# Attention and feed-forward stage: both heads of a pair processed together, four row/column groups in the FFN, and re-planned PSUM and SBUF pools

A Trainium2 kernel in Tile, reviewed for correctness before it was run.

## The reference

~~~python
import numpy as np
import jax
import jax.numpy as jnp
def _softmax(x, axis=-1):
    return jax.nn.softmax(x, axis=axis)
def _gelu(x):
    return jax.nn.gelu(x, approximate=True)
def _silu(x):
    return jax.nn.silu(x)
def _sigmoid(x):
    return jax.nn.sigmoid(x)
def _layernorm(x, axis=-1, eps=1e-5):
    m = jnp.mean(x, axis=axis, keepdims=True)
    v = jnp.var(x, axis=axis, keepdims=True)
    return (x - m) / jnp.sqrt(v + eps)
def _scatter_add(tgt, idx, src, axis=0):
    return tgt.at[idx].add(src)
def _segment_sum(src, seg, n):
    return jax.ops.segment_sum(src, seg, n)
kernel_name = 'mk_conv_attn_hybrid_d2_conv_nchw384_bd3b13'
def setup_inputs(seed: int = 0):
    np.random.seed(seed)
    _w = jnp.asarray
    def _rec_inputs():
        import jax
        import jax.numpy as jnp
        _gk = jax.random.key(seed)
        x = -0.0005963 + 1.001 * jax.random.normal(jax.random.fold_in(_gk, 1), (8, 384, 32, 32), jnp.float32)
        return x
    x = _rec_inputs()
    def _L0_conv_setup():
        import jax, jax.numpy as jnp
        import numpy as np
        D_STATE = 16
        D_CONV = 4
        def rmsnorm(x, w, eps=1e-06):
            return x * jax.lax.rsqrt(jnp.mean(x * x, axis=-1, keepdims=True) + eps) * w
        def silu(x):
            return x * jax.nn.sigmoid(x)
        def mamba(x, in_proj_w, conv1d_w, conv1d_b, x_proj_w, dt_proj_w, dt_proj_b, A_log, D_param, out_proj_w):
            B, L, C = x.shape
            dt_rank = dt_proj_w.shape[1]
            xz = jnp.einsum('blc,ec->ble', x, in_proj_w)
            u, z = jnp.split(xz, 2, axis=-1)
            uc = jax.lax.conv_general_dilated(u.transpose(0, 2, 1), conv1d_w[:, None, :], (1,), [(D_CONV - 1, 0)], dimension_numbers=('NCH', 'OIH', 'NCH'), feature_group_count=C)
            u = silu((uc + conv1d_b[None, :, None]).transpose(0, 2, 1))
            x_dbl = jnp.einsum('blc,ec->ble', u, x_proj_w)
            dt, Bm, Cm = jnp.split(x_dbl, [dt_rank, dt_rank + D_STATE], axis=-1)
            delta = jax.nn.softplus(jnp.einsum('blr,dr->bld', dt, dt_proj_w) + dt_proj_b)
            A = -jnp.exp(A_log)
            deltaA = jnp.exp(delta[..., None] * A)
            deltaBu = (delta * u)[..., None] * Bm[:, :, None, :]
            def step(h, inp):
                dA, dBu, c = inp
                h = dA * h + dBu
                return (h, jnp.einsum('bdn,bn->bd', h, c))
            h0 = jnp.zeros((B, C, D_STATE), x.dtype)
            _, ys = jax.lax.scan(step, h0, (deltaA.transpose(1, 0, 2, 3), deltaBu.transpose(1, 0, 2, 3), Cm.transpose(1, 0, 2)))
            y = ys.transpose(1, 0, 2) + u * D_param
            y = y * silu(z)
            return jnp.einsum('bld,od->blo', y, out_proj_w)
        key = jax.random.key(seed)
        ks = jax.random.split(key, 10)
        B, C, H, W = (8, 384, 32, 32)
        dt_rank = 24
        s = 0.02
        f32 = jnp.float32
        return {'x': jax.random.normal(ks[0], (B, C, H, W), f32), 'norm_w': jnp.ones((C,), f32), 'in_proj_w': jax.random.normal(ks[1], (2 * C, C), f32) * s, 'conv1d_w': jax.random.normal(ks[2], (C, D_CONV), f32) * 0.2, 'conv1d_b': jnp.zeros((C,), f32), 'x_proj_w': jax.random.normal(ks[3], (dt_rank + 2 * D_STATE, C), f32) * s, 'dt_proj_w': jax.random.normal(ks[4], (C, dt_rank), f32) * 0.1, 'dt_proj_b': jax.random.uniform(ks[5], (C,), f32, -4.0, -2.0), 'A_log': jnp.log(jnp.tile(jnp.arange(1, D_STATE + 1, dtype=f32), (C, 1))), 'D_param': jnp.ones((C,), f32), 'out_proj_w': jax.random.normal(ks[6], (C, C), f32) * s, 'scale_mod': jnp.full((1,), 0.25, f32), 'dw_w': jax.random.normal(ks[7], (C, 3, 3), f32) * 0.1, 'dw_b': jnp.zeros((C,), f32), 'res_scale': jnp.full((1,), 0.5, f32)}
    _L0_conv_all = _L0_conv_setup()
    _L0_conv_in = {k: v for k, v in _L0_conv_all.items() if k in ('norm_w', 'in_proj_w', 'conv1d_w', 'conv1d_b', 'x_proj_w', 'dt_proj_w', 'dt_proj_b', 'A_log', 'D_param', 'out_proj_w', 'scale_mod', 'dw_w', 'dw_b', 'res_scale', )}
    del _L0_conv_all
    def _L1_attn_setup():
        import jax, jax.numpy as jnp
        import numpy as np
        B, T, C = (4, 2048, 384)
        NUM_HEADS, HEAD_SIZE = (6, 64)
        key = jax.random.key(seed)
        ks = jax.random.split(key, 6)
        s = 1.0 / np.sqrt(C)
        return {'x': jax.random.normal(ks[0], (B, T, C), dtype=jnp.float32), 'Wq': jax.random.normal(ks[1], (C, NUM_HEADS * HEAD_SIZE), dtype=jnp.float32) * s, 'bq': jnp.zeros((NUM_HEADS * HEAD_SIZE,), dtype=jnp.float32), 'Wk': jax.random.normal(ks[2], (C, NUM_HEADS * HEAD_SIZE), dtype=jnp.float32) * s, 'bk': jnp.zeros((NUM_HEADS * HEAD_SIZE,), dtype=jnp.float32), 'Wv': jax.random.normal(ks[3], (C, NUM_HEADS * HEAD_SIZE), dtype=jnp.float32) * s, 'bv': jnp.zeros((NUM_HEADS * HEAD_SIZE,), dtype=jnp.float32), 'Wo': jax.random.normal(ks[4], (NUM_HEADS * HEAD_SIZE, C), dtype=jnp.float32) * s, 'bo': jnp.zeros((C,), dtype=jnp.float32)}
    _L1_attn_all = _L1_attn_setup()
    _L1_attn_in = {k: v for k, v in _L1_attn_all.items() if k in ('Wq', 'bq', 'Wk', 'bk', 'Wv', 'bv', 'Wo', 'bo', )}
    del _L1_attn_all
    def _L1_ffn_setup():
        import jax, jax.numpy as jnp
        import numpy as np
        D_MODEL = 384
        D_FF = 1536
        key = jax.random.key(seed)
        k_x, k1, k2, k3, k4 = jax.random.split(key, 5)
        std = 0.02
        return {'x': jax.random.normal(k_x, (16, 2048, D_MODEL), dtype=jnp.float32), 'c_fc_1': std * jax.random.normal(k1, (1536, 32), dtype=jnp.float32), 'c_fc_2': std * jax.random.normal(k2, (1, 12), dtype=jnp.float32), 'c_proj_1': std * jax.random.normal(k3, (32, 1536), dtype=jnp.float32), 'c_proj_2': std * jax.random.normal(k4, (12, 1), dtype=jnp.float32)}
    _L1_ffn_all = _L1_ffn_setup()
    _L1_ffn_in = {k: v for k, v in _L1_ffn_all.items() if k in ('c_fc_1', 'c_fc_2', 'c_proj_1', 'c_proj_2', )}
    del _L1_ffn_all
    return {
        "x": x,
        "L0_conv_norm_w": _L0_conv_in["norm_w"],
        "L0_conv_in_proj_w": _L0_conv_in["in_proj_w"],
        "L0_conv_conv1d_w": _L0_conv_in["conv1d_w"],
        "L0_conv_conv1d_b": _L0_conv_in["conv1d_b"],
        "L0_conv_x_proj_w": _L0_conv_in["x_proj_w"],
        "L0_conv_dt_proj_w": _L0_conv_in["dt_proj_w"],
        "L0_conv_dt_proj_b": _L0_conv_in["dt_proj_b"],
        "L0_conv_A_log": _L0_conv_in["A_log"],
        "L0_conv_D_param": _L0_conv_in["D_param"],
        "L0_conv_out_proj_w": _L0_conv_in["out_proj_w"],
        "L0_conv_scale_mod": _L0_conv_in["scale_mod"],
        "L0_conv_dw_w": _L0_conv_in["dw_w"],
        "L0_conv_dw_b": _L0_conv_in["dw_b"],
        "L0_conv_res_scale": _L0_conv_in["res_scale"],
        "L1_attn_Wq": _L1_attn_in["Wq"],
        "L1_attn_bq": _L1_attn_in["bq"],
        "L1_attn_Wk": _L1_attn_in["Wk"],
        "L1_attn_bk": _L1_attn_in["bk"],
        "L1_attn_Wv": _L1_attn_in["Wv"],
        "L1_attn_bv": _L1_attn_in["bv"],
        "L1_attn_Wo": _L1_attn_in["Wo"],
        "L1_attn_bo": _L1_attn_in["bo"],
        "L1_ffn_c_fc_1": _L1_ffn_in["c_fc_1"],
        "L1_ffn_c_fc_2": _L1_ffn_in["c_fc_2"],
        "L1_ffn_c_proj_1": _L1_ffn_in["c_proj_1"],
        "L1_ffn_c_proj_2": _L1_ffn_in["c_proj_2"],
    }
def reference(x, L0_conv_norm_w, L0_conv_in_proj_w, L0_conv_conv1d_w, L0_conv_conv1d_b, L0_conv_x_proj_w, L0_conv_dt_proj_w, L0_conv_dt_proj_b, L0_conv_A_log, L0_conv_D_param, L0_conv_out_proj_w, L0_conv_scale_mod, L0_conv_dw_w, L0_conv_dw_b, L0_conv_res_scale, L1_attn_Wq, L1_attn_bq, L1_attn_Wk, L1_attn_bk, L1_attn_Wv, L1_attn_bv, L1_attn_Wo, L1_attn_bo, L1_ffn_c_fc_1, L1_ffn_c_fc_2, L1_ffn_c_proj_1, L1_ffn_c_proj_2):
    import jax
    import jax.numpy as jnp
    def _L0_conv_ref(x, norm_w, in_proj_w, conv1d_w, conv1d_b, x_proj_w, dt_proj_w, dt_proj_b, A_log, D_param, out_proj_w, scale_mod, dw_w, dw_b, res_scale):
        import jax, jax.numpy as jnp
        import numpy as np
        D_STATE = 16
        D_CONV = 4
        def rmsnorm(x, w, eps=1e-06):
            return x * jax.lax.rsqrt(jnp.mean(x * x, axis=-1, keepdims=True) + eps) * w
        def silu(x):
            return x * jax.nn.sigmoid(x)
        def mamba(x, in_proj_w, conv1d_w, conv1d_b, x_proj_w, dt_proj_w, dt_proj_b, A_log, D_param, out_proj_w):
            B, L, C = x.shape
            dt_rank = dt_proj_w.shape[1]
            xz = jnp.einsum('blc,ec->ble', x, in_proj_w)
            u, z = jnp.split(xz, 2, axis=-1)
            uc = jax.lax.conv_general_dilated(u.transpose(0, 2, 1), conv1d_w[:, None, :], (1,), [(D_CONV - 1, 0)], dimension_numbers=('NCH', 'OIH', 'NCH'), feature_group_count=C)
            u = silu((uc + conv1d_b[None, :, None]).transpose(0, 2, 1))
            x_dbl = jnp.einsum('blc,ec->ble', u, x_proj_w)
            dt, Bm, Cm = jnp.split(x_dbl, [dt_rank, dt_rank + D_STATE], axis=-1)
            delta = jax.nn.softplus(jnp.einsum('blr,dr->bld', dt, dt_proj_w) + dt_proj_b)
            A = -jnp.exp(A_log)
            deltaA = jnp.exp(delta[..., None] * A)
            deltaBu = (delta * u)[..., None] * Bm[:, :, None, :]
            def step(h, inp):
                dA, dBu, c = inp
                h = dA * h + dBu
                return (h, jnp.einsum('bdn,bn->bd', h, c))
            h0 = jnp.zeros((B, C, D_STATE), x.dtype)
            _, ys = jax.lax.scan(step, h0, (deltaA.transpose(1, 0, 2, 3), deltaBu.transpose(1, 0, 2, 3), Cm.transpose(1, 0, 2)))
            y = ys.transpose(1, 0, 2) + u * D_param
            y = y * silu(z)
            return jnp.einsum('bld,od->blo', y, out_proj_w)
        B, C, H, W = x.shape
        x_cl = x.transpose(0, 2, 3, 1)
        xn_cl = rmsnorm(x_cl, norm_w)
        x_norm = xn_cl.transpose(0, 3, 1, 2)
        x_flat = xn_cl.reshape(B, H * W, C)
        mparams = (in_proj_w, conv1d_w, conv1d_b, x_proj_w, dt_proj_w, dt_proj_b, A_log, D_param, out_proj_w)
        fwd = mamba(x_flat, *mparams)
        bwd = jnp.flip(mamba(jnp.flip(x_flat, axis=1), *mparams), axis=1)
        g = (fwd + bwd) * scale_mod
        global_feat = g.reshape(B, H, W, C).transpose(0, 3, 1, 2)
        conv = jax.lax.conv_general_dilated(x_norm, dw_w[:, None, :, :], (1, 1), [(1, 1), (1, 1)], dimension_numbers=('NCHW', 'OIHW', 'NCHW'), feature_group_count=C)
        local_feat = jax.nn.sigmoid(conv + dw_b[None, :, None, None]) * x_norm
        return x + res_scale * (global_feat + local_feat)
    def _L1_attn_ref(x, Wq, bq, Wk, bk, Wv, bv, Wo, bo):
        import jax, jax.numpy as jnp
        import numpy as np
        B, T, C = (4, 2048, 384)
        NUM_HEADS, HEAD_SIZE = (6, 64)
        b, t, c = x.shape
        h, d = (NUM_HEADS, HEAD_SIZE)
        q = (x @ Wq + bq).reshape(b, t, h, d)
        k = (x @ Wk + bk).reshape(b, t, h, d)
        v = (x @ Wv + bv).reshape(b, t, h, d)
        scores = jnp.einsum('bthd,bshd->bhts', q, k) / jnp.sqrt(jnp.float32(d))
        causal = jnp.tril(jnp.ones((t, t), dtype=bool))
        scores = jnp.where(causal, scores, -jnp.inf)
        weights = jax.nn.softmax(scores, axis=-1)
        ctx = jnp.einsum('bhts,bshd->bthd', weights, v).reshape(b, t, h * d)
        return ctx @ Wo + bo
    def _L1_ffn_ref(x, c_fc_1, c_fc_2, c_proj_1, c_proj_2):
        import jax, jax.numpy as jnp
        import numpy as np
        D_MODEL = 384
        D_FF = 1536
        w_fc = jnp.kron(c_fc_1, c_fc_2)
        w_proj = jnp.kron(c_proj_1, c_proj_2)
        h = x @ w_fc.T
        h = jax.nn.gelu(h, approximate=False)
        out = h @ w_proj.T
        return out
    def _gn(v, G=32, eps=1e-5):
        B_, C_, H_, W_ = v.shape
        g = v.reshape(B_, G, C_ // G, H_, W_)
        m = jnp.mean(g, axis=(2, 3, 4), keepdims=True)
        s = jnp.var(g, axis=(2, 3, 4), keepdims=True)
        return ((g - m) / jnp.sqrt(s + eps)).reshape(v.shape)
    def _ln_c(v, eps=1e-6):
        m = jnp.mean(v, axis=1, keepdims=True)
        s = jnp.var(v, axis=1, keepdims=True)
        return (v - m) / jnp.sqrt(s + eps)
    def _ln_t(v, eps=1e-5):
        m = jnp.mean(v, axis=-1, keepdims=True)
        s = jnp.var(v, axis=-1, keepdims=True)
        return (v - m) / jnp.sqrt(s + eps)
    def _to_tokens(v):
        B_, C_, H_, W_ = v.shape
        return v.reshape(B_, C_, H_ * W_).transpose(0, 2, 1)
    def _from_tokens(t, like):
        B_, C_, H_, W_ = like.shape
        return t.transpose(0, 2, 1).reshape(B_, C_, H_, W_)
    x = _L0_conv_ref(x, L0_conv_norm_w, L0_conv_in_proj_w, L0_conv_conv1d_w, L0_conv_conv1d_b, L0_conv_x_proj_w, L0_conv_dt_proj_w, L0_conv_dt_proj_b, L0_conv_A_log, L0_conv_D_param, L0_conv_out_proj_w, L0_conv_scale_mod, L0_conv_dw_w, L0_conv_dw_b, L0_conv_res_scale)
    t = _to_tokens(x)
    t = t + _L1_attn_ref(_ln_t(t), L1_attn_Wq, L1_attn_bq, L1_attn_Wk, L1_attn_bk, L1_attn_Wv, L1_attn_bv, L1_attn_Wo, L1_attn_bo)
    t = t + _L1_ffn_ref(_ln_t(t), L1_ffn_c_fc_1, L1_ffn_c_fc_2, L1_ffn_c_proj_1, L1_ffn_c_proj_2)
    x = _from_tokens(t, x)
    return x
_drawn_inputs = setup_inputs
def setup_inputs(seed=0):
    import zlib
    import numpy as np
    out = dict(_drawn_inputs(seed))
    spreads = {'L0_conv_norm_w': (1.0, 0.2),
     'L0_conv_conv1d_b': (0.0, 0.1),
     'L0_conv_D_param': (1.0, 0.2),
     'L0_conv_dw_b': (0.0, 0.1),
     'L1_attn_bq': (0.0, 0.1),
     'L1_attn_bk': (0.0, 0.1),
     'L1_attn_bv': (0.0, 0.1),
     'L1_attn_bo': (0.0, 0.1)}
    factors = {}
    for name, (base, spread) in spreads.items():
        noise = np.random.default_rng([zlib.crc32(name.encode()), seed]).standard_normal(out[name].shape)
        drawn = base * np.exp(spread * noise) if base else spread * noise
        out[name] = jnp.asarray(drawn.astype(out[name].dtype))
    for name, factor in factors.items():
        out[name] = (out[name] * factor).astype(out[name].dtype)
    return out
~~~

## The kernel before

This version passed the check below.

~~~python
from contextlib import ExitStack
import concourse.bass as bass
import concourse.tile as tile
from concourse import mybir
from concourse._compat import with_exitstack
from concourse.masks import make_causal_mask, make_identity
F32 = mybir.dt.float32
AF = mybir.ActivationFunctionType
ALU = mybir.AluOpType
AX = mybir.AxisListType
PSUM = bass.MemoryType.PSUM
DRAM = bass.MemoryType.DRAM
P = 128
B, C, H, W = 8, 384, 32, 32
L = H * W
CT = C // P
HALF = 512
NH = L // HALF
RH = HALF // W
NS = 16
RANK = 24
NG = 2
XD = RANK + 2 * NS
HEADS, HD = 6, 64
FF = 1536
FT = FF // P
KI, KO = 32, 12
COLS = {}
_n = 0
for _name, _w in (
    ("norm_w", 1), ("conv1d_b", 1), ("dt_b", 1), ("D", 1), ("dw_b", 1),
    ("bq", 1), ("bk", 1), ("bo", 1), ("fc2", 1),
    ("conv1d_w", 4), ("dw_w", 9), ("A_log", NS),
):
    COLS[_name] = (_n, _w)
    _n += _w
NCOL = _n
@with_exitstack
def conv_attn_hybrid_kernel(
    ctx: ExitStack,
    tc: tile.TileContext,
    x: bass.AP,
    chan: bass.AP,
    in_wT: bass.AP,
    xp_wT: bass.AP,
    dt_wT: bass.AP,
    out_wT: bass.AP,
    scale_mod: bass.AP,
    res_scale: bass.AP,
    Wq: bass.AP,
    Wk: bass.AP,
    Wv: bass.AP,
    bv: bass.AP,
    Wo: bass.AP,
    fc1T: bass.AP,
    proj1T: bass.AP,
    proj2: bass.AP,
    out: bass.AP,
):
    nc = tc.nc
    const = ctx.enter_context(tc.tile_pool(name="const", bufs=1))
    dram = ctx.enter_context(tc.tile_pool(name="dram", bufs=1, space=DRAM))
    ident = const.tile([P, P], F32, name="ident")
    make_identity(nc, ident)
    ones = const.tile([P, P], F32, name="ones")
    nc.gpsimd.memset(ones, 1.0)
    eps6 = const.tile([P, 1], F32, name="eps6")
    nc.gpsimd.memset(eps6, 1e-6)
    eps5 = const.tile([P, 1], F32, name="eps5")
    nc.gpsimd.memset(eps5, 1e-5)
    cv = const.tile([P, CT, NCOL], F32, name="cv")
    nc.sync.dma_start(cv, chan.rearrange("(c p) k -> p c k", p=P))
    def col(name, c, k=0):
        i = COLS[name][0] + k
        return cv[:, c, i : i + 1]
    x1d = [dram.tile([C, L], F32, name=f"x1d_{b}", tag=f"x1d_{b}") for b in range(B)]
    def mm(out_, lhsT, rhs, first, last):
        nc.tensor.matmul(out_, lhsT=lhsT, rhs=rhs, start=first, stop=last)
    def rsqrt_mean(dst, ssum, eps):
        nc.scalar.activation(dst, ssum, AF.Ln, bias=eps, scale=1.0 / C)
        nc.scalar.activation(dst, dst, AF.Exp, scale=-0.5)
    with ExitStack() as s0:
        w0 = s0.enter_context(tc.tile_pool(name="w0", bufs=1))
        big = s0.enter_context(tc.tile_pool(name="big", bufs=1))
        unit = s0.enter_context(tc.tile_pool(name="unit", bufs=2))
        tmp = s0.enter_context(tc.tile_pool(name="tmp", bufs=4))
        scan = s0.enter_context(tc.tile_pool(name="scan", bufs=3))
        dsc = s0.enter_context(tc.tile_pool(name="dsc", bufs=3, space=DRAM))
        psm = s0.enter_context(tc.tile_pool(name="psm", bufs=5, space=PSUM))
        psy = s0.enter_context(tc.tile_pool(name="psy", bufs=1, space=PSUM))
        w_in = w0.tile([P, CT, 2 * C], F32, name="w_in")
        nc.sync.dma_start(w_in, in_wT.rearrange("(c p) e -> p c e", p=P))
        w_xp = w0.tile([P, CT, XD], F32, name="w_xp")
        nc.sync.dma_start(w_xp, xp_wT.rearrange("(c p) e -> p c e", p=P))
        w_dt = w0.tile([RANK, C], F32, name="w_dt")
        nc.sync.dma_start(w_dt, dt_wT)
        w_out = w0.tile([P, CT, C], F32, name="w_out")
        nc.sync.dma_start(w_out, out_wT.rearrange("(c p) e -> p c e", p=P))
        res = w0.tile([P, 1], F32, name="res")
        nc.sync.dma_start(res, res_scale.partition_broadcast(P))
        rsm = w0.tile([P, 1], F32, name="rsm")
        nc.sync.dma_start(rsm, scale_mod.partition_broadcast(P))
        nc.vector.tensor_mul(rsm, rsm, res)
        nA = w0.tile([P, CT, NS], F32, name="nA")
        a0 = COLS["A_log"][0]
        nc.scalar.activation(nA, cv[:, :, a0 : a0 + NS], AF.Exp)
        nc.vector.tensor_scalar_mul(nA, nA, -1.0)
        dg1 = w0.tile([P, CT, 4, P], F32, name="dg1")
        dg2 = w0.tile([P, CT, 9, P], F32, name="dg2")
        for c in range(CT):
            for k in range(4):
                nc.vector.tensor_scalar_mul(dg1[:, c, k, :], ident, col("conv1d_w", c, k))
            for k in range(9):
                nc.gpsimd.tensor_scalar_mul(dg2[:, c, k, :], ident, col("dw_w", c, k))
        def t2k(name):
            return tmp.tile([P, HALF], F32, tag="t2k", name=name)
        def t6k(name):
            return tmp.tile([P, CT, HALF], F32, tag="t6k", name=name, bufs=3)
        def ps(name, rows=P):
            return psm.tile([rows, HALF], F32, tag="m", name=name)
        def rows(t, c, hf, dy=0, dx=0):
            return t[:, c, 1 + hf * RH + dy : 1 + hf * RH + dy + RH, 1 + dx : 1 + dx + W]
        def grid(t):
            return t.rearrange("p (r w) -> p r w", w=W)
        def prepare(b, xp, ur):
            nc.gpsimd.memset(xp[:, :, 0 : H + 2 : H + 1, :], 0.0)
            nc.gpsimd.memset(xp[:, :, 1 : H + 1, 0 : W + 2 : W + 1], 0.0)
            nc.gpsimd.memset(ur[:, :, 0:3], 0.0)
            nc.gpsimd.memset(ur[:, :, L + 3 : L + 6], 0.0)
            xb = x[b].rearrange("(c p) h w -> p c (h w)", p=P)
            for hf in range(NH):
                xt = t6k(f"xt_{b}_{hf}")
                nc.sync.dma_start(xt, xb[:, :, hf * HALF : (hf + 1) * HALF])
                pss = ps(f"pss_{b}_{hf}")
                for c in range(CT):
                    sq = t2k(f"sq_{b}_{hf}_{c}")
                    nc.gpsimd.tensor_mul(sq, xt[:, c, :], xt[:, c, :])
                    mm(pss, ones, sq, c == 0, c == CT - 1)
                yield
                rs = t2k(f"rs_{b}_{hf}")
                rsqrt_mean(rs, pss, eps6)
                for c in range(CT):
                    nc.vector.scalar_tensor_tensor(
                        rows(xp, c, hf), grid(xt[:, c, :]), col("norm_w", c), grid(rs),
                        ALU.mult, ALU.mult,
                    )
                yield
                for m in range(CT):
                    pu = ps(f"pu_{b}_{hf}_{m}")
                    for c in range(CT):
                        mm(grid(pu), w_in[:, c, m * P : (m + 1) * P], rows(xp, c, hf), c == 0, c == CT - 1)
                    nc.scalar.copy(ur[:, m, 3 + hf * HALF : 3 + (hf + 1) * HALF], pu)
                    yield
        def unit_tiles(b, d, hf):
            n = f"{b}_{d}_{hf}"
            u = unit.tile([P, CT, HALF], F32, tag="u", name=f"u_{n}")
            de = unit.tile([P, CT, HALF], F32, tag="de", name=f"de_{n}")
            du = unit.tile([P, CT, HALF], F32, tag="du", name=f"du_{n}")
            bcd = dsc.tile([2 * NS, HALF], F32, tag="bcd", name=f"bcd_{n}")
            return u, de, du, bcd
        def unit_inputs(b, d, hf, ur, tiles):
            n = f"{b}_{d}_{hf}"
            u, de, du, bcd = tiles
            xd = unit.tile([XD, HALF], F32, tag="xd", name=f"xd_{n}")
            for c in range(CT):
                pc = ps(f"pc_{n}_{c}")
                for k in range(4):
                    o = hf * HALF + (k if d == 0 else 6 - k)
                    mm(pc, dg1[:, c, k, :], ur[:, c, o : o + HALF], k == 0, k == 3)
                nc.scalar.activation(u[:, c, :], pc, AF.Identity, bias=col("conv1d_b", c))
                yield
            nc.scalar.activation(u, u, AF.Silu)
            yield
            px = ps(f"px_{n}", XD)
            for c in range(CT):
                mm(px, w_xp[:, c, :], u[:, c, :], c == 0, c == CT - 1)
            nc.vector.tensor_copy(xd, px)
            nc.sync.dma_start(bcd, xd[RANK:XD, :])
            yield
            e = t6k(f"e_{n}")
            for c in range(CT):
                pd = ps(f"pd_{n}_{c}")
                mm(pd, w_dt[:, c * P : (c + 1) * P], xd[0:RANK, :], True, True)
                nc.scalar.activation(e[:, c, :], pd, AF.Abs, bias=col("dt_b", c))
                nc.vector.tensor_scalar(de[:, c, :], pd, col("dt_b", c), 0.0, ALU.add, ALU.max)
            yield
            nc.scalar.activation(e, e, AF.Exp, scale=-1.0)
            ln = t6k(f"ln_{n}")
            nc.scalar.activation(ln, e, AF.Ln, bias=ones[:, 0:1])
            nc.vector.tensor_scalar(du, e, 1.0, 1.0, ALU.add, ALU.subtract)
            nc.gpsimd.tensor_sub(du, e, du)
            yield
            nc.gpsimd.tensor_add(de, de, du)
            nc.vector.tensor_add(de, de, ln)
            nc.vector.tensor_mul(du, de, u)
            yield
        def selective_scan(b, d, hf, first, inputs, state, ysb, step):
            n = f"{b}_{d}_{hf}"
            u, de, du, bcd = inputs
            rev = slice(None, None, -1) if d else slice(None)
            end = 0 if d else HALF - 1
            src = bcd.rearrange("(a n) t -> a n t", a=2)
            py = [psy.tile([P, HALF], F32, tag=f"y{c}", name=f"py_{n}_{c}") for c in range(CT)]
            for g in range(NS // NG):
                bc = scan.tile([P, 2, NG, HALF], F32, tag="bc", name=f"bc_{n}_{g}")
                nc.sync.dma_start(bc, src[:, g * NG : (g + 1) * NG, :].partition_broadcast(P))
                for c in range(CT):
                    dA = scan.tile([P, NG, HALF], F32, tag="dA", name=f"dA_{n}_{g}_{c}")
                    h = scan.tile([P, NG, HALF], F32, tag="h", name=f"h_{n}_{g}_{c}", bufs=4)
                    for j in range(NG):
                        s = g * NG + j
                        nc.scalar.activation(dA[:, j, :], de[:, c, :], AF.Exp, scale=nA[:, c, s : s + 1])
                    nc.gpsimd.tensor_mul(
                        h, du[:, c, :].unsqueeze(1).to_broadcast([P, NG, HALF]), bc[:, 0]
                    )
                    for j in range(NG):
                        s = g * NG + j
                        nc.vector.tensor_tensor_scan(
                            h[:, j, rev], dA[:, j, rev], h[:, j, rev],
                            0.0 if first else state[:, c, s : s + 1],
                            ALU.mult, ALU.add,
                        )
                    if first:
                        nc.scalar.copy(
                            state[:, c, g * NG : (g + 1) * NG],
                            h[:, :, end : end + 1].rearrange("p n o -> p (n o)"),
                        )
                    nc.vector.tensor_mul(h, h, bc[:, 1])
                    if c == 0:
                        nc.gpsimd.tensor_add(h[:, 0, :], h[:, 0, :], h[:, 1, :])
                        mm(py[c], ident, h[:, 0, :], g == 0, g == NS // NG - 1)
                    else:
                        mm(py[c], ident, h[:, 0, :], g == 0, False)
                        mm(py[c], ident, h[:, 1, :], False, g == NS // NG - 1)
                    step()
            for c in range(CT):
                if d == 0:
                    nc.vector.scalar_tensor_tensor(
                        ysb[:, c, :], u[:, c, :], col("D", c), py[c], ALU.mult, ALU.add
                    )
                else:
                    yb = t2k(f"yb_{n}_{c}")
                    nc.vector.scalar_tensor_tensor(yb, u[:, c, :], col("D", c), py[c], ALU.mult, ALU.add)
                    nc.gpsimd.tensor_add(ysb[:, c, :], ysb[:, c, :], yb)
        def close(b, hf, xp, ysb):
            n = f"{b}_{hf}"
            z = t6k(f"z_{n}")
            for m in range(CT):
                pz = ps(f"pz_{n}_{m}")
                for c in range(CT):
                    mm(grid(pz), w_in[:, c, C + m * P : C + (m + 1) * P], rows(xp, c, hf), c == 0, c == CT - 1)
                nc.scalar.copy(z[:, m, :], pz)
                yield
            nc.scalar.activation(z, z, AF.Silu)
            nc.vector.tensor_mul(ysb, ysb, z)
            lf = t6k(f"lf_{n}")
            for m in range(CT):
                pw = ps(f"pw_{n}_{m}")
                for k in range(9):
                    mm(grid(pw), dg2[:, m, k, :], rows(xp, m, hf, k // 3 - 1, k % 3 - 1), k == 0, k == 8)
                    if k % 3 == 2:
                        yield
                nc.scalar.activation(lf[:, m, :], pw, AF.Identity, bias=col("dw_b", m))
            nc.scalar.activation(lf, lf, AF.Sigmoid)
            yield
            for m in range(CT):
                xr = t2k(f"xr_{n}_{m}")
                nc.sync.dma_start(
                    xr, x[b, m * P : (m + 1) * P].rearrange("p h w -> p (h w)")[:, hf * HALF : (hf + 1) * HALF]
                )
                nc.vector.tensor_mul(grid(lf[:, m, :]), grid(lf[:, m, :]), rows(xp, m, hf))
                nc.vector.scalar_tensor_tensor(xr, lf[:, m, :], res, xr, ALU.mult, ALU.add)
                pg = ps(f"pg_{n}_{m}")
                for c in range(CT):
                    mm(pg, w_out[:, c, m * P : (m + 1) * P], ysb[:, c, :], c == 0, c == CT - 1)
                nc.vector.scalar_tensor_tensor(xr, pg, rsm, xr, ALU.mult, ALU.add)
                nc.sync.dma_start(x1d[b][m * P : (m + 1) * P, hf * HALF : (hf + 1) * HALF], xr)
                yield
        def image_tiles(b):
            xp = big.tile([P, CT, H + 2, W + 2], F32, tag="xp", name=f"xp_{b}", bufs=2)
            ur = big.tile([P, CT, L + 6], F32, tag="ur", name=f"ur_{b}")
            return xp, ur
        n_prepare, n_unit, n_close = 10, 8, 16
        n_steps = NS // NG * CT
        class Beside:
            def __init__(self):
                self.gens, self.total, self.done, self.steps = [], 0, 0, 0
            def add(self, gen, n):
                self.gens.append(gen)
                self.total += n
            def one(self):
                while self.gens:
                    try:
                        next(self.gens[0])
                        return
                    except StopIteration:
                        self.gens.pop(0)
            def step(self):
                self.steps += 1
                while self.done * n_steps < self.total * self.steps:
                    self.one()
                    self.done += 1
            def finish(self):
                while self.gens:
                    self.one()
        order = [(b, d, hf) for b in range(B) for d, hf in ((0, 0), (0, 1), (1, 1), (1, 0))]
        image = image_tiles(0)
        nxt = unit_tiles(*order[0])
        beside = Beside()
        beside.add(prepare(0, *image), n_prepare)
        beside.add(unit_inputs(*order[0], image[1], nxt), n_unit)
        beside.finish()
        waiting = None
        for i, (b, d, hf) in enumerate(order):
            cur = nxt
            beside = Beside()
            if waiting is not None:
                beside.add(waiting, n_close)
                waiting = None
            if i % 4 == 0:
                xp = image[0]
                ysb = [
                    big.tile([P, CT, HALF], F32, tag="ysb", name=f"ysb_{b}_{k}", bufs=2) for k in range(NH)
                ]
            if i % 2 == 0:
                state = unit.tile([P, CT, NS], F32, tag="state", name=f"state_{b}_{d}")
            if i + 1 < len(order):
                if i % 4 == 3:
                    image = image_tiles(b + 1)
                    beside.add(prepare(b + 1, *image), n_prepare)
                nxt = unit_tiles(*order[i + 1])
                beside.add(unit_inputs(*order[i + 1], image[1], nxt), n_unit)
            selective_scan(b, d, hf, i % 2 == 0, cur, state, ysb[hf], beside.step)
            beside.finish()
            if d == 1:
                waiting = close(b, hf, xp, ysb[hf])
        for _ in waiting:
            pass
    w1 = ctx.enter_context(tc.tile_pool(name="w1", bufs=1))
    tok = ctx.enter_context(tc.tile_pool(name="tok", bufs=2))
    att = ctx.enter_context(tc.tile_pool(name="att", bufs=2))
    sm = ctx.enter_context(tc.tile_pool(name="sm", bufs=6))
    pss_ = ctx.enter_context(tc.tile_pool(name="pss", bufs=2, space=PSUM))
    pst_ = ctx.enter_context(tc.tile_pool(name="pst", bufs=2, space=PSUM))
    psc_ = ctx.enter_context(tc.tile_pool(name="psc", bufs=2, space=PSUM))
    wts = {}
    for name, src in (("q", Wq), ("k", Wk), ("v", Wv), ("o", Wo)):
        wts[name] = w1.tile([P, CT, C], F32, name=f"w_{name}")
        nc.sync.dma_start(wts[name], src.rearrange("(c p) e -> p c e", p=P))
    bvb = w1.tile([P, C], F32, name="bvb")
    nc.sync.dma_start(bvb, bv.partition_broadcast(P))
    w_fc1 = w1.tile([KI, FF], F32, name="w_fc1")
    nc.sync.dma_start(w_fc1, fc1T)
    w_p1 = w1.tile([P, FT, KI], F32, name="w_p1")
    nc.sync.dma_start(w_p1, proj1T.rearrange("(f p) i -> p f i", p=P))
    neg = w1.tile([P, P], F32, name="neg")
    make_causal_mask(nc, neg, mask_val=-1e30)
    kr1 = w1.tile([P, CT, KI], F32, name="kr1")
    for c in range(CT):
        nc.vector.tensor_scalar_mul(kr1[:, c, :], ones[:, 0:KI], col("fc2", c))
    kr2 = w1.tile([KI, C], F32, name="kr2")
    nc.sync.dma_start(kr2, proj2.partition_broadcast(KI))
    nc.gpsimd.affine_select(
        kr1, kr1, pattern=[[P, CT], [-KO, KI]], compare_op=ALU.is_ge, fill=0.0, base=0, channel_multiplier=1
    )
    nc.gpsimd.affine_select(
        kr1, kr1, pattern=[[-P, CT], [KO, KI]], compare_op=ALU.is_ge, fill=0.0, base=KO - 1, channel_multiplier=-1
    )
    nc.gpsimd.affine_select(
        kr2, kr2, pattern=[[1, C]], compare_op=ALU.is_ge, fill=0.0, base=0, channel_multiplier=-KO
    )
    nc.gpsimd.affine_select(
        kr2, kr2, pattern=[[-1, C]], compare_op=ALU.is_ge, fill=0.0, base=KO - 1, channel_multiplier=KO
    )
    def wide(name, rows=P):
        return pss_.tile([rows, L], F32, tag="s", name=name)
    def halves():
        return [slice(hf * HALF, (hf + 1) * HALF) for hf in range(NH)]
    def layernorm(dst, src, n):
        pm = wide(f"pm_{n}")
        for hs in halves():
            for c in range(CT):
                mm(pm[:, hs], ones, src[:, c, hs], c == 0, c == CT - 1)
        for c in range(CT):
            nc.vector.scalar_tensor_tensor(dst[:, c, :], pm, -1.0 / C, src[:, c, :], ALU.mult, ALU.add)
        pv = wide(f"pv_{n}")
        sqs = []
        for c in range(CT):
            sq = att.tile([P, L], F32, tag="w4k", name=f"lsq_{n}_{c}", bufs=5)
            nc.scalar.activation(sq, dst[:, c, :], AF.Square)
            sqs.append(sq)
        for hs in halves():
            for c in range(CT):
                mm(pv[:, hs], ones, sqs[c][:, hs], c == 0, c == CT - 1)
        rs = att.tile([P, L], F32, tag="w4k", name=f"lrs_{n}", bufs=5)
        rsqrt_mean(rs, pv, eps5)
        for c in range(CT):
            nc.gpsimd.tensor_mul(dst[:, c, :], dst[:, c, :], rs)
    def start(b):
        x1 = tok.tile([P, CT, L], F32, tag="x1", name=f"x1_{b}")
        nc.sync.dma_start(x1, x1d[b].rearrange("(c p) t -> p c t", p=P))
        xn = tok.tile([P, CT, L], F32, tag="xn", name=f"xn_{b}")
        layernorm(xn, x1, f"a{b}")
        qT = tok.tile([P, CT, L], F32, tag="qT", name=f"qT_{b}", bufs=1)
        kT = tok.tile([P, CT, L], F32, tag="kT", name=f"kT_{b}", bufs=1)
        v = tok.tile([P, L // P, C], F32, tag="v", name=f"v_{b}", bufs=1)
        for m in range(CT):
            for w, dst in (("q", qT), ("k", kT)):
                pq = wide(f"p{w}_{b}_{m}")
                for hs in halves():
                    for c in range(CT):
                        mm(pq[:, hs], wts[w][:, c, m * P : (m + 1) * P], xn[:, c, hs], c == 0, c == CT - 1)
                if w == "q":
                    nc.vector.tensor_scalar(
                        dst[:, m, :], pq, col("bq", m), HD**-0.5, ALU.add, ALU.mult
                    )
                else:
                    nc.scalar.activation(dst[:, m, :], pq, AF.Identity, bias=col("bk", m))
        for t in range(L // P):
            pv = psc_.tile([P, HALF], F32, tag="c", name=f"pvv_{b}_{t}")
            for c in range(CT):
                mm(pv[:, 0:C], xn[:, c, t * P : (t + 1) * P], wts["v"][:, c, :], c == 0, c == CT - 1)
            nc.vector.tensor_add(v[:, t, :], pv[:, 0:C], bvb)
        return x1, qT, kT, v
    def attend(b, hp, hf, qT, kT, v, cT):
        pc = psc_.tile([P, HALF], F32, tag="c", name=f"pc_{b}_{hp}_{hf}")
        nq = HALF // P
        for hh in range(2):
            r = slice(hh * HD, (hh + 1) * HD)
            head = 2 * hp + hh
            n = f"{b}_{head}_{hf}"
            pT = att.tile([P, L // P, nq, P], F32, tag="pT", name=f"pT_{n}")
            for qi in range(nq):
                i = hf * nq + qi
                nk = (i + 1) * P
                s = wide(f"s_{n}_{qi}")
                for k0 in range(0, nk, HALF):
                    k1 = min(nk, k0 + HALF)
                    diag = k1 == nk
                    mm(s[:, k0:k1], qT[r, hp, i * P : nk], kT[r, hp, k0:k1], True, not diag)
                    if diag:
                        mm(s[:, i * P : nk], ident, neg, False, True)
                nmax = sm.tile([P, 1], F32, tag="nmax", name=f"nmax_{n}_{qi}")
                nc.vector.tensor_reduce(nmax, s[:, 0:nk], AX.X, ALU.max, negate=True)
                p = att.tile([P, L], F32, tag="w4k", name=f"p_{n}_{qi}", bufs=5)
                den = sm.tile([P, 1], F32, tag="den", name=f"den_{n}_{qi}")
                nc.scalar.activation(p[:, 0:nk], s[:, 0:nk], AF.Exp, bias=nmax, accum_out=den)
                nc.vector.reciprocal(den, den)
                nc.gpsimd.tensor_scalar(p[:, 0:nk], p[:, 0:nk], den, 1.0, ALU.mult, ALU.mult)
                for j0 in range(0, i + 1, 4):
                    j1 = min(i + 1, j0 + 4)
                    t = pst_.tile([P, 4, P], F32, tag="t", name=f"t_{n}_{qi}_{j0}")
                    for j in range(j0, j1):
                        nc.tensor.transpose(t[:, j - j0, :], p[:, j * P : (j + 1) * P], ident)
                    if j0 == 0:
                        nc.vector.tensor_copy(pT[:, j0:j1, qi, :], t[:, 0 : j1 - j0, :])
                    else:
                        nc.scalar.copy(pT[:, j0:j1, qi, :], t[:, 0 : j1 - j0, :])
            nj = (hf + 1) * nq
            for j in range(nj):
                q0 = max(0, j - hf * nq)
                mm(
                    pc[r, q0 * P : HALF],
                    v[:, j, head * HD : (head + 1) * HD],
                    pT[:, j, q0:nq, :].rearrange("p q t -> p (q t)"),
                    j == 0,
                    j == nj - 1,
                )
        nc.scalar.copy(cT[:, hp, hf * HALF : (hf + 1) * HALF], pc)
    def project(b, x1, cT):
        for m in range(CT):
            po = wide(f"po_{b}_{m}")
            for hs in halves():
                for c in range(CT):
                    mm(po[:, hs], wts["o"][:, c, m * P : (m + 1) * P], cT[:, c, hs], c == 0, c == CT - 1)
            nc.vector.scalar_tensor_tensor(x1[:, m, :], po, col("bo", m), x1[:, m, :], ALU.add, ALU.add)
    def feed_forward(b, x1):
        xn = tok.tile([P, CT, L], F32, tag="xn", name=f"xn2_{b}")
        layernorm(xn, x1, f"f{b}")
        y = att.tile([KI, L], F32, tag="y", name=f"y_{b}", bufs=1)
        py = wide(f"pyf_{b}", KI)
        for hs in halves():
            for c in range(CT):
                mm(py[:, hs], kr1[:, c, :], xn[:, c, hs], c == 0, c == CT - 1)
        nc.vector.tensor_copy(y, py)
        pz = [psc_.tile([KI, HALF], F32, tag="c", name=f"pzf_{b}_{hf}") for hf in range(NH)]
        for f in range(FT):
            ph = wide(f"ph_{b}_{f}")
            for hs in halves():
                mm(ph[:, hs], w_fc1[:, f * P : (f + 1) * P], y[:, hs], True, True)
            g = att.tile([P, L], F32, tag="w4k", name=f"g_{b}_{f}", bufs=5)
            nc.scalar.activation(g, ph, AF.Gelu)
            for hf, hs in enumerate(halves()):
                mm(pz[hf], w_p1[:, f, :], g[:, hs], f == 0, f == FT - 1)
        z = att.tile([KI, L], F32, tag="y", name=f"zf_{b}", bufs=1)
        for hf, hs in enumerate(halves()):
            nc.vector.tensor_copy(z[:, hs], pz[hf])
        ob = out[b].rearrange("(c p) h w -> c p (h w)", p=P)
        for m in range(CT):
            pe = wide(f"pe_{b}_{m}")
            for hs in halves():
                mm(pe[:, hs], kr2[:, m * P : (m + 1) * P], z[:, hs], True, True)
            nc.vector.tensor_add(x1[:, m, :], pe, x1[:, m, :])
            nc.sync.dma_start(ob[m], x1[:, m, :])
    for b in range(B):
        x1, qT, kT, v = start(b)
        cT = tok.tile([P, CT, L], F32, tag="xn", name=f"cT_{b}")
        for hp in range(HEADS // 2):
            for hf in range(NH):
                attend(b, hp, hf, qT, kT, v, cT)
        project(b, x1, cT)
        feed_forward(b, x1)
def _layout(i):
    import numpy as np
    g = {k: np.asarray(a) for k, a in i.items()}
    l0, at, ff = "L0_conv_", "L1_attn_", "L1_ffn_"
    cols = {
        "norm_w": g[l0 + "norm_w"],
        "conv1d_b": g[l0 + "conv1d_b"],
        "dt_b": g[l0 + "dt_proj_b"],
        "D": g[l0 + "D_param"],
        "dw_b": g[l0 + "dw_b"],
        "bq": g[at + "bq"],
        "bk": g[at + "bk"],
        "bo": g[at + "bo"],
        "fc2": np.tile(g[ff + "c_fc_2"].reshape(-1), KI),
        "conv1d_w": g[l0 + "conv1d_w"],
        "dw_w": g[l0 + "dw_w"].reshape(C, 9),
        "A_log": g[l0 + "A_log"],
    }
    chan = np.concatenate([cols[k].reshape(C, w) for k, (_, w) in COLS.items()], axis=1)
    return {
        "x": g["x"],
        "chan": chan,
        "in_wT": g[l0 + "in_proj_w"].T,
        "xp_wT": g[l0 + "x_proj_w"].T,
        "dt_wT": g[l0 + "dt_proj_w"].T,
        "out_wT": g[l0 + "out_proj_w"].T,
        "scale_mod": g[l0 + "scale_mod"],
        "res_scale": g[l0 + "res_scale"],
        "Wq": g[at + "Wq"],
        "Wk": g[at + "Wk"],
        "Wv": g[at + "Wv"],
        "bv": g[at + "bv"],
        "Wo": g[at + "Wo"],
        "fc1T": g[ff + "c_fc_1"].T,
        "proj1T": g[ff + "c_proj_1"].T,
        "proj2": np.tile(g[ff + "c_proj_2"].reshape(-1), KI),
    }
_OUT = ((B, C, H, W), "float32")
def kernel(**inputs):
    import numpy as np
    import concourse.bacc as bacc
    from concourse.bass_utils import run_bass_kernel_spmd
    nc = bacc.Bacc("TRN2", target_bir_lowering=False, num_devices=1)
    arrays, args = {}, []
    for name, a in _layout(inputs).items():
        a = np.ascontiguousarray(a)
        arrays[f"in_{name}"] = a
        args.append(nc.dram_tensor(f"in_{name}", a.shape, mybir.dt.from_np(a.dtype), kind="ExternalInput").ap())
    args.append(nc.dram_tensor("out_0", _OUT[0], mybir.dt.from_np(np.dtype(_OUT[1])), kind="ExternalOutput").ap())
    with tile.TileContext(nc) as tc:
        conv_attn_hybrid_kernel(tc, *args)
    r = run_bass_kernel_spmd(nc, [arrays], core_ids=[0])
    return r.results[0]["out_0"]
~~~

## The change

The second stage is rearranged to fill TensorE better. Attention handles the two heads of a pair side by side: their K=64 score matmuls use opposite row halves and separate banks, one reduction covers both heads, and the context matmuls alternate between output halves. The feed-forward block replicates its 32-row latent into four row groups, so K=32 and M=32 matmuls land on different array tiles. The four partial results are summed by a 128-row expansion matrix. PSUM becomes three two-bank pairs plus two single banks.

~~~diff
--- before.py
+++ after.py
@@ -24,8 +24,9 @@
 HEADS, HD = 6, 64
 FF = 1536
 FT = FF // P
 KI, KO = 32, 12
+RG = P // KI
 COLS = {}
 _n = 0
 for _name, _w in (
     ("norm_w", 1), ("conv1d_b", 1), ("dt_b", 1), ("D", 1), ("dw_b", 1),
@@ -339,42 +340,46 @@
     w1 = ctx.enter_context(tc.tile_pool(name="w1", bufs=1))
     tok = ctx.enter_context(tc.tile_pool(name="tok", bufs=2))
     att = ctx.enter_context(tc.tile_pool(name="att", bufs=2))
     sm = ctx.enter_context(tc.tile_pool(name="sm", bufs=6))
-    pss_ = ctx.enter_context(tc.tile_pool(name="pss", bufs=2, space=PSUM))
-    pst_ = ctx.enter_context(tc.tile_pool(name="pst", bufs=2, space=PSUM))
+    psp_ = ctx.enter_context(tc.tile_pool(name="psp", bufs=3, space=PSUM))
     psc_ = ctx.enter_context(tc.tile_pool(name="psc", bufs=2, space=PSUM))
     wts = {}
     for name, src in (("q", Wq), ("k", Wk), ("v", Wv), ("o", Wo)):
         wts[name] = w1.tile([P, CT, C], F32, name=f"w_{name}")
         nc.sync.dma_start(wts[name], src.rearrange("(c p) e -> p c e", p=P))
     bvb = w1.tile([P, C], F32, name="bvb")
     nc.sync.dma_start(bvb, bv.partition_broadcast(P))
-    w_fc1 = w1.tile([KI, FF], F32, name="w_fc1")
-    nc.sync.dma_start(w_fc1, fc1T)
+    w_fc1 = w1.tile([P, FT // RG, P], F32, name="w_fc1")
+    for r in range(RG):
+        nc.sync.dma_start(
+            w_fc1[r * KI : (r + 1) * KI], fc1T.rearrange("i (a r e) -> r i a e", r=RG, e=P)[r]
+        )
     w_p1 = w1.tile([P, FT, KI], F32, name="w_p1")
     nc.sync.dma_start(w_p1, proj1T.rearrange("(f p) i -> p f i", p=P))
     neg = w1.tile([P, P], F32, name="neg")
     make_causal_mask(nc, neg, mask_val=-1e30)
-    kr1 = w1.tile([P, CT, KI], F32, name="kr1")
+    kr1 = w1.tile([P, CT, RG, KI], F32, name="kr1")
     for c in range(CT):
-        nc.vector.tensor_scalar_mul(kr1[:, c, :], ones[:, 0:KI], col("fc2", c))
-    kr2 = w1.tile([KI, C], F32, name="kr2")
-    nc.sync.dma_start(kr2, proj2.partition_broadcast(KI))
-    nc.gpsimd.affine_select(
-        kr1, kr1, pattern=[[P, CT], [-KO, KI]], compare_op=ALU.is_ge, fill=0.0, base=0, channel_multiplier=1
-    )
-    nc.gpsimd.affine_select(
-        kr1, kr1, pattern=[[-P, CT], [KO, KI]], compare_op=ALU.is_ge, fill=0.0, base=KO - 1, channel_multiplier=-1
-    )
-    nc.gpsimd.affine_select(
-        kr2, kr2, pattern=[[1, C]], compare_op=ALU.is_ge, fill=0.0, base=0, channel_multiplier=-KO
-    )
-    nc.gpsimd.affine_select(
-        kr2, kr2, pattern=[[-1, C]], compare_op=ALU.is_ge, fill=0.0, base=KO - 1, channel_multiplier=KO
-    )
-    def wide(name, rows=P):
-        return pss_.tile([rows, L], F32, tag="s", name=name)
+        nc.vector.tensor_scalar_mul(kr1[:, c], ones.rearrange("p (r i) -> p r i", i=KI), col("fc2", c))
+        for base, sign in ((c * P, 1), (KO - 1 - c * P, -1)):
+            nc.gpsimd.affine_select(
+                kr1[:, c], kr1[:, c], pattern=[[0, RG], [-sign * KO, KI]], compare_op=ALU.is_ge, fill=0.0,
+                base=base, channel_multiplier=sign,
+            )
+    kr2 = w1.tile([P, C], F32, name="kr2")
+    nc.sync.dma_start(kr2, proj2.partition_broadcast(P))
+    for r in range(RG):
+        k2 = kr2[r * KI : (r + 1) * KI]
+        for base, sign in ((0, 1), (KO - 1, -1)):
+            nc.gpsimd.affine_select(
+                k2, k2, pattern=[[sign, C]], compare_op=ALU.is_ge, fill=0.0, base=base,
+                channel_multiplier=-sign * KO,
+            )
+    def pair(name):
+        return psp_.tile([P, 2, HALF], F32, tag="s", name=name)
+    def wide(name):
+        return pair(name).rearrange("p a t -> p (a t)")
     def halves():
         return [slice(hf * HALF, (hf + 1) * HALF) for hf in range(NH)]
     def layernorm(dst, src, n):
         pm = wide(f"pm_{n}")
@@ -424,46 +429,62 @@
         return x1, qT, kT, v
     def attend(b, hp, hf, qT, kT, v, cT):
         pc = psc_.tile([P, HALF], F32, tag="c", name=f"pc_{b}_{hp}_{hf}")
         nq = HALF // P
-        for hh in range(2):
-            r = slice(hh * HD, (hh + 1) * HD)
-            head = 2 * hp + hh
-            n = f"{b}_{head}_{hf}"
-            pT = att.tile([P, L // P, nq, P], F32, tag="pT", name=f"pT_{n}")
-            for qi in range(nq):
-                i = hf * nq + qi
-                nk = (i + 1) * P
-                s = wide(f"s_{n}_{qi}")
-                for k0 in range(0, nk, HALF):
-                    k1 = min(nk, k0 + HALF)
-                    diag = k1 == nk
-                    mm(s[:, k0:k1], qT[r, hp, i * P : nk], kT[r, hp, k0:k1], True, not diag)
-                    if diag:
-                        mm(s[:, i * P : nk], ident, neg, False, True)
-                nmax = sm.tile([P, 1], F32, tag="nmax", name=f"nmax_{n}_{qi}")
-                nc.vector.tensor_reduce(nmax, s[:, 0:nk], AX.X, ALU.max, negate=True)
-                p = att.tile([P, L], F32, tag="w4k", name=f"p_{n}_{qi}", bufs=5)
-                den = sm.tile([P, 1], F32, tag="den", name=f"den_{n}_{qi}")
-                nc.scalar.activation(p[:, 0:nk], s[:, 0:nk], AF.Exp, bias=nmax, accum_out=den)
-                nc.vector.reciprocal(den, den)
-                nc.gpsimd.tensor_scalar(p[:, 0:nk], p[:, 0:nk], den, 1.0, ALU.mult, ALU.mult)
+        n = f"{b}_{hp}_{hf}"
+        top, bottom = slice(0, HD), slice(HD, P)
+        pT = att.tile([P, 2, (hf + 1) * nq, nq, P], F32, tag=f"pT{hf}", name=f"pT_{n}", bufs=1)
+        for qi in range(nq):
+            i = hf * nq + qi
+            nk = (i + 1) * P
+            segs = [(k0, min(nk, k0 + HALF)) for k0 in range(0, nk, HALF)]
+            ss = []
+            nmax = sm.tile([P, 2, 2], F32, tag="nmax", name=f"nmax_{n}_{qi}")
+            for g, (k0, k1) in enumerate(segs):
+                s = pair(f"s_{n}_{qi}_{g}")
+                ss.append(s)
+                diag = k1 == nk
+                for hh, r in enumerate((top, bottom)):
+                    mm(s[:, hh, 0 : k1 - k0], qT[r, hp, i * P : nk], kT[r, hp, k0:k1], True, not diag)
+                if diag:
+                    for hh in range(2):
+                        mm(s[:, hh, i * P - k0 : k1 - k0], ident, neg, False, True)
+                nc.vector.tensor_reduce(nmax[:, g, :], s[:, :, 0 : k1 - k0], AX.X, ALU.max, negate=True)
+            if len(segs) > 1:
+                nc.vector.tensor_tensor(nmax[:, 0, :], nmax[:, 0, :], nmax[:, 1, :], ALU.min)
+            den = sm.tile([P, 2, 2], F32, tag="den", name=f"den_{n}_{qi}")
+            p = att.tile([P, 2, L], F32, tag="w8k", name=f"p_{n}_{qi}", bufs=2)
+            for hh in range(2):
+                for g, (k0, k1) in enumerate(segs):
+                    nc.scalar.activation(
+                        p[:, hh, k0:k1], ss[g][:, hh, 0 : k1 - k0], AF.Exp, bias=nmax[:, 0, hh : hh + 1],
+                        accum_out=den[:, g, hh : hh + 1],
+                    )
+            if len(segs) > 1:
+                nc.vector.tensor_add(den[:, 0, :], den[:, 0, :], den[:, 1, :])
+            nc.vector.reciprocal(den[:, 0, :], den[:, 0, :])
+            for hh in range(2):
+                nc.gpsimd.tensor_scalar(
+                    p[:, hh, 0:nk], p[:, hh, 0:nk], den[:, 0, hh : hh + 1], 1.0, ALU.mult, ALU.mult
+                )
                 for j0 in range(0, i + 1, 4):
                     j1 = min(i + 1, j0 + 4)
-                    t = pst_.tile([P, 4, P], F32, tag="t", name=f"t_{n}_{qi}_{j0}")
+                    t = psc_.tile([P, 4, P], F32, tag="c", name=f"t_{n}_{hh}_{qi}_{j0}")
                     for j in range(j0, j1):
-                        nc.tensor.transpose(t[:, j - j0, :], p[:, j * P : (j + 1) * P], ident)
+                        nc.tensor.transpose(t[:, j - j0, :], p[:, hh, j * P : (j + 1) * P], ident)
                     if j0 == 0:
-                        nc.vector.tensor_copy(pT[:, j0:j1, qi, :], t[:, 0 : j1 - j0, :])
+                        nc.vector.tensor_copy(pT[:, hh, j0:j1, qi, :], t[:, 0 : j1 - j0, :])
                     else:
-                        nc.scalar.copy(pT[:, j0:j1, qi, :], t[:, 0 : j1 - j0, :])
-            nj = (hf + 1) * nq
-            for j in range(nj):
-                q0 = max(0, j - hf * nq)
+                        nc.scalar.copy(pT[:, hh, j0:j1, qi, :], t[:, 0 : j1 - j0, :])
+        nj = (hf + 1) * nq
+        for j in range(nj):
+            q0 = max(0, j - hf * nq)
+            for hh, r in enumerate((top, bottom)):
+                head = 2 * hp + hh
                 mm(
                     pc[r, q0 * P : HALF],
                     v[:, j, head * HD : (head + 1) * HD],
-                    pT[:, j, q0:nq, :].rearrange("p q t -> p (q t)"),
+                    pT[:, hh, j, q0:nq, :].rearrange("p q t -> p (q t)"),
                     j == 0,
                     j == nj - 1,
                 )
         nc.scalar.copy(cT[:, hp, hf * HALF : (hf + 1) * HALF], pc)
@@ -476,26 +497,31 @@
             nc.vector.scalar_tensor_tensor(x1[:, m, :], po, col("bo", m), x1[:, m, :], ALU.add, ALU.add)
     def feed_forward(b, x1):
         xn = tok.tile([P, CT, L], F32, tag="xn", name=f"xn2_{b}")
         layernorm(xn, x1, f"f{b}")
-        y = att.tile([KI, L], F32, tag="y", name=f"y_{b}", bufs=1)
-        py = wide(f"pyf_{b}", KI)
+        y = att.tile([P, L], F32, tag="y", name=f"y_{b}", bufs=1)
+        py = wide(f"pyf_{b}")
         for hs in halves():
             for c in range(CT):
-                mm(py[:, hs], kr1[:, c, :], xn[:, c, hs], c == 0, c == CT - 1)
+                mm(py[:, hs], kr1[:, c].rearrange("p r i -> p (r i)"), xn[:, c, hs], c == 0, c == CT - 1)
         nc.vector.tensor_copy(y, py)
-        pz = [psc_.tile([KI, HALF], F32, tag="c", name=f"pzf_{b}_{hf}") for hf in range(NH)]
-        for f in range(FT):
-            ph = wide(f"ph_{b}_{f}")
-            for hs in halves():
-                mm(ph[:, hs], w_fc1[:, f * P : (f + 1) * P], y[:, hs], True, True)
-            g = att.tile([P, L], F32, tag="w4k", name=f"g_{b}_{f}", bufs=5)
-            nc.scalar.activation(g, ph, AF.Gelu)
-            for hf, hs in enumerate(halves()):
-                mm(pz[hf], w_p1[:, f, :], g[:, hs], f == 0, f == FT - 1)
-        z = att.tile([KI, L], F32, tag="y", name=f"zf_{b}", bufs=1)
+        z = att.tile([P, L], F32, tag="y2", name=f"zf_{b}", bufs=1)
         for hf, hs in enumerate(halves()):
-            nc.vector.tensor_copy(z[:, hs], pz[hf])
+            pz = psc_.tile([P, HALF], F32, tag="c", name=f"pzf_{b}_{hf}")
+            for a in range(FT // RG):
+                for r0 in range(0, RG, 2):
+                    ph = pair(f"ph_{b}_{hf}_{a}_{r0}")
+                    for r in (r0, r0 + 1):
+                        rows_ = slice(r * KI, (r + 1) * KI)
+                        mm(ph[:, r - r0, :], w_fc1[rows_, a, :], y[rows_, hs], True, True)
+                    g = att.tile([P, 2, HALF], F32, tag="w4k", name=f"g_{b}_{hf}_{a}_{r0}", bufs=5)
+                    nc.scalar.activation(g, ph, AF.Gelu)
+                    for r in (r0, r0 + 1):
+                        mm(
+                            pz[r * KI : (r + 1) * KI, :], w_p1[:, a * RG + r, :], g[:, r - r0, :], a == 0,
+                            a == FT // RG - 1,
+                        )
+            nc.vector.tensor_copy(z[:, hs], pz)
         ob = out[b].rearrange("(c p) h w -> c p (h w)", p=P)
         for m in range(CT):
             pe = wide(f"pe_{b}_{m}")
             for hs in halves():
~~~

## The check

The check is the build for the chip, then a run in the instruction-level simulator with its race detector on. The run must end, and the outputs must be finite and agree with the reference within bounds. The ways it can end:

A. it passes
B. a data race: two accesses to the same memory (SBUF, PSUM or DRAM) that nothing orders, a PSUM bank conflict among them
C. a semaphore race: a wait that different increments can meet, or an increment or clear that is not ordered with a wait and can change what the wait sees
D. deadlock or hang: instructions wait on each other for ever, whether the build finds the cycle, the simulator stops, or the run times out
E. NaN or inf turns up in an output or on the way
F. wrong values: finite, but they differ from the reference by more than the check allows
G. a read of memory that was never written or still holds another tile's data, or an access out of bounds
H. the build refuses the kernel: no space, an operand or instruction that the hardware rules do not allow, or a check of the builder such as low-precision accumulation
I. the chip stops the program with an error

## The review, before the run

**Space.** PSUM: `psp` takes 3 × 2 banks and `psc` 2 × 1, so all 8 are used.

SBUF per partition in the second stage:
- `w1` is 26,624 B.
- `tok` is 86,016 B.
- `att` is 94,208 B: `w4k` 20,480, `w8k` 16,384, `pT0` 16,384, `pT1` 32,768, `y` and `y2` 8,192.
- `sm` is about 384 B and `const` about 1,570 B.

The total is about 208,800 B. The unchanged first stage needs about 211,400 B and already built, so this fits.

**Score banks.** `s[:, hh, ...]` puts head 0 and head 1 in different banks of the pair. The adjacent row-tile matmuls on `top` and `bottom` therefore never share a bank. The mask matmul writes `i * P - k0 : k1 - k0`: 0:128 for i=4, 384:512 for i=7 and for i=3. These are right.

**Softmax.** `nmax[:, g, :]` holds negated maxima, and `ALU.min` over segments gives the negated overall maximum. `den` is summed over `g` before the reciprocal. With one segment, row 1 of both tiles is neither written nor read.

**Context accumulation.** The halves `pc[r, ...]` are now interleaved with both groups open in one bank. The Trainium skill's PSUM page says a starting matmul clears bits only on the 32-partition quadrants it writes. Heads at 0–63 and 64–127 do not disturb each other. The four `pz` groups occupy one quadrant each and are safe for the same reason.

**pT coverage.** The read `q0:nq` with `q0 = max(0, j - hf * nq)` requires j ≤ hf·nq + qi. That is exactly what the transpose loop writes. `pT0` with 4 and `pT1` with 8 key blocks match `nj`.

**Slots.** `t` and `pc` share tag `c` with two slots. `pc` is first written after all transposes of its call. The next call's transposes can use the other slot until `nc.scalar.copy(cT...)` frees `pc`. A query tile holds at most two of three score pairs, and their release needs only the exponentials. `p` has two slots, freed by transposes. The single-slot `pT` tiles are freed by context matmuls that wait on nothing later. No cycle was found. `z` has its own tag `y2`, needed because `y` is still read for the second half.

**FFN layout.** `"i (a r e) -> r i a e"` places block f = 4a + r in row group r, and `w_p1[:, a * RG + r, :]` uses the same f. `kr1` with pattern step 0 over `RG` replicates y into four groups. The condition c·128 + p − 12i lies in [0, 11], as before. `z` holds four partials over 128 rows, and the K=128 matmul with the replicated `kr2` sums them. All 128 rows of `pz` are written before `tensor_copy`.

**kr2 masks.** Each slice `kr2[r * KI : (r + 1) * KI]` uses the same `base`, so the channel index must count from the slice's first partition. If it counted absolutely, groups 1–3 would be masked wrongly. Relative counting is the expected reading, but no earlier line in this kernel confirms it.

**Least trusted.** The r=3 matmuls start operands at partition 96 (`w_fc1[rows_, a, :]`, `y[rows_, hs]`) and output at 96 (`pz[r * KI : ...]`), with no explicit tile position. The earlier kernel only showed the builder accepting 0 and 64. The Trainium skill's TensorE page lists 0/32/64/96 as legal starts and reports 16-tile packing, so the array permits it. A narrower check in the builder would be a refusal.

**Races.** Every cross-engine access goes through Tile tiles, with no hand-written semaphore. `wide` returns a view of a `pair` tile, so tracking should be kept. The second maximum must finish before any exponential, so VectorE and ScalarE do not read one score bank together.

**Numerics.** Everything remains fp32. Only summation order changes.

A 0.60, B 0.02, C 0.01, D 0.03, E 0.01, F 0.07, G 0.02, H 0.23, I 0.01

Forecast: A.

## The result

The version passed the check. It also gave the right result on a Trainium2 chip.

## An earlier try

An earlier version of this change failed with a data race:

~~~text
PsumBankConflict: PSUM bank conflict (core 0): PE WRITE(s_0_0_0_0_0_12788) and the earlier PE WRITE(s_0_0_0_0_0_12788) both use PSUM bank 2, partitions 0-31, and nothing orders them: the earlier instruction is PE instruction #2841 and engine PE is only synchronized with PE instructions through #2834. PSUM collision: two Tensor Engine matmuls from different row tiles (stationary operands at SBUF partitions 0 and 64, tiling mode 64x128) write the same PSUM bank quadrant (partitions 0-127 and 0-127) without ordering. The PE array runs different row tiles of one tiling mode concurrently; on trn2 this is NRT error 1004 (PSUM_COLLISION) at 4 or more fp32 columns per matmul and silently wrong sums at 1-2 columns. Order the two with a semaphore wait, or put them on different banks. (neuron-cc's scheduler fences such pairs, in a pass concourse does not run; Tile serializes the accesses to each PSUM bank.)
[cut]
~~~

From that version to this one:

~~~diff
--- before.py
+++ after.py
@@ -446,9 +446,8 @@
                 for hh, r in enumerate((top, bottom)):
                     mm(s[:, hh, 0 : k1 - k0], qT[r, hp, i * P : nk], kT[r, hp, k0:k1], True, not diag)
                 if diag:
-                    for k, rs in enumerate(((bottom, top), (top, bottom))):
-                        for hh, r in enumerate(rs):
-                            mm(s[:, hh, i * P - k0 : k1 - k0], ident[r, :], neg[r, :], False, k == 1)
+                    for hh in range(2):
+                        mm(s[:, hh, i * P - k0 : k1 - k0], ident, neg, False, True)
                 nc.vector.tensor_reduce(nmax[:, g, :], s[:, :, 0 : k1 - k0], AX.X, ALU.max, negate=True)
             if len(segs) > 1:
                 nc.vector.tensor_tensor(nmax[:, 0, :], nmax[:, 0, :], nmax[:, 1, :], ALU.min)
~~~

## Which parts matter

Each of these was run through the same check:

- the change without its part at lines 465 to 497 (from `pT[:, j, q0:nq, :].rearrange("p q t -> p (q t)"),`) of the kernel before: was refused by the build ("ValueError: Input dims and shape must have the same length. input_dims = [["p"], ["q"], ["t"]], input_shape = [128, 4, 4, 128] /   line 584, in kernel: conv_attn_hybrid_kernel(tc, *args) /   line 531, in conv_attn_hybrid_kernel: attend(b, hp, hf, qT, kT, v, cT)")

## Why

**Score and mask banks.** This is the place the earlier try decides. In `mm(s[:, hh, 0 : k1 - k0], qT[r, hp, i * P : nk], kT[r, hp, k0:k1], True, not diag)`, `hh` chooses both the row half (`top` or `bottom`) and the bank of the pair. The two 64-row matmuls can overlap, but they write different banks.

The earlier try kept this and also split the causal mask by row half: `for k, rs in enumerate(((bottom, top), (top, bottom)))`. Counting its code for head 0, one bank received a score from rows 0–63, then a half mask from rows 64–127, then a half mask from rows 0–63. The tool refused it: "two Tensor Engine matmuls from different row tiles (stationary operands at SBUF partitions 0 and 64, tiling mode 64x128) write the same PSUM bank quadrant".

The passing version writes `mm(s[:, hh, i * P - k0 : k1 - k0], ident, neg, False, True)`, a full 128-row matmul. Each score bank on the diagonal then sees one 64-row tile and one full-array write; the others see the score alone. The kernel before had the same sequence in one bank and passed. The message speaks of "different row tiles of one tiling mode", so a change of mode falls outside it. That reading is inferred; no text shown speaks of two modes.

**FFN first matmul.** The same hazard exists here with 32-row tiles. `ph[:, r - r0, :]` gives row groups `r0` and `r0 + 1` separate banks. A `ph` slot comes back only after `nc.scalar.activation(g, ph, AF.Gelu)` has read it, so a later row group in that bank is ordered by the slot release. Putting both groups in one bank would repeat the refused pattern (not run).

**Interleaved accumulation groups.** `pc[r, ...]` holds two open groups in one bank, on partitions 0–63 and 64–127. `pz[r * KI : (r + 1) * KI, :]` holds four, one per quadrant. The Trainium skill's PSUM page says a starting matmul clears written-bits only in the quadrants it writes, and that different column tiles may share a bank on disjoint partitions. If the clear covered the whole bank, head 1's start would make head 0's `j == 1` matmul overwrite its first key block. By estimate that would change early tokens by a tenth or more, which the comparison should show though its bounds are not printed, and it passed.

**Context read of `pT`.** `pT[:, hh, j, q0:nq, :]` had to move together with the new tile shape. With that part left out, `pT[:, j, q0:nq, :]` indexes the head with `j` and leaves four dimensions. The build refused it with `input_shape = [128, 4, 4, 128]`, which matches `hf == 0`, `j == 0`. That run stopped in `attend`, so it says nothing of the FFN lines left out with it.

**Space and slots.** The pools take 3 × 2 + 2 × 1 = 8 banks. `t` and `pc` share tag `c`, but `pc` is first written after its own call's transposes. The build found no slot cycle. It also accepted operands and outputs starting at partition 96.

**Not settled.** The FFN term is tiny. With weights of scale 0.02, `h` is about 0.008, the 32 latents about 0.003, and the term about 6e-5, against a residual of order 1. The bounds are not shown. A correct result therefore says little about the `kr1` and `kr2` masks, the mapping f = 4a + r, or the sum of four partials. By reading they are right if `affine_select` counts channels from the slice's first partition. If it counted absolutely, groups 1–3 of `kr2` would be all zero, and the typical error would still be only about 5e-5.

## On a chip

The simulator applies a rule for which PE writes to one bank need ordering; it does not show that the array itself holds a full-array mask matmul behind a 64-row score matmul. Here one chip run also gave the right result. The rule rests on the tool message and the Trainium skill's PSUM page, while no text shown speaks of the ordering across tiling modes, which is supported here by these runs.

## The review in hindsight

The forecast was right. The deciding step was "The adjacent row-tile matmuls on `top` and `bottom` therefore never share a bank", together with the per-quadrant argument for `pc` and `pz`.

The score check stopped one write early. The mask also writes both banks, and the review tested only its columns: "0:128 for i=4, 384:512 for i=7 and for i=3". It did not ask which array rows the mask uses, and that is where the earlier try failed. The full `ident` and `neg` operands, and the same sequence in the kernel before, would have closed it.

The banks of `ph`, where 32-row groups meet the same rule, are not discussed, though `ph[:, r - r0, :]` settles them.

"`z` has its own tag `y2`, needed because `y` is still read" may claim too much. The second half needs PE, ScalarE, the other `c` slot, and pair and `w4k` slots that it frees itself, so by reading a shared slot would cost overlap and make no cycle (not run).

The doubt over `kr2` was well placed, but the review did not weigh how small the FFN term is, so the pass hardly answers it.

## What to carry to other kernels

When matmuls are split over row groups of the array, list for each PSUM bank and quadrant every matmul that writes it, with its operands' start partition and row count, including mask or bias matmuls added to the same accumulation. Two row tiles of one tiling mode must not write the same bank quadrant unordered; give each its own bank. Column tiles in different quadrants may share a bank and keep separate accumulation groups open.
